# A change to a kernel

A Trainium2 kernel in raw Bass. Each change is traced through the code before it is run; then its result is given, and at the end why.

## The inputs

From the reference program:

~~~python
kernel_name = 'mk_gnn_resnorm_d2_gnn_r8_799a5f'
~~~

The reference program's inputs, by name, type and shape:

~~~text
x: float32 [6250, 48]
src: int32 [200000]
dst: int32 [200000]
edge_attr_40: float32 [200000, 40]
edge_weight: float32 [200000]
node_type_119: int32 [6250]
node_vec: float32 [6250]
L0_gnn_Wq: float32 [4, 48, 48]
L0_gnn_gq: float32 [4, 48]
L0_gnn_bq: float32 [4, 48]
L0_gnn_Wk: float32 [4, 48, 48]
L0_gnn_gk: float32 [4, 48]
L0_gnn_bk: float32 [4, 48]
L0_gnn_Wm: float32 [4, 48, 48]
L0_gnn_Wu: float32 [4, 96, 48]
L0_gnn_go: float32 [4, 48]
L0_gnn_bo: float32 [4, 48]
L0_gnn_F1W: float32 [40, 48]
L0_gnn_F1b: float32 [48]
L0_gnn_F2W: float32 [48, 48]
L0_gnn_F2b: float32 [48]
L0_gnn_gn: float32 [48]
L0_gnn_bn: float32 [48]
L0_gnn_emb: float32 [119, 32]
L0_gnn_adapt: float32 [32, 32]
~~~

## The kernel

This version passes the check below. Parts that the changes do not touch are left out, as marked.

~~~python
from contextlib import ExitStack
import concourse.bass as bass
from concourse import mybir
F32 = mybir.dt.float32
I32 = mybir.dt.int32
BF16 = mybir.dt.bfloat16
ALU = mybir.AluOpType
ACT = mybir.ActivationFunctionType
AX = mybir.AxisListType.X
P = 128
N = 6250
E = 200000
H = 48
RBF = 40
L = 4
GF = 32
NELEM = 119
NB = (N + P) // P
NN = NB * P
T = 1568
S = P * T
TC = 28
PAIRS = T // TC // 2
ROW = 44
C_CW, C_DST, C_SRC = 40, 41, 42
ST = 50
# ... lines 27 to 32 stand in the diff
CUT = 6.0
PI = 3.14159265358979
class Chain:
    def __init__(self, eng, sem, base=0):
        self.eng, self.sem, self.base, self.k = eng, sem, base, 0
    def link(self, ins):
        self.k += 1
        ins.then_inc(self.sem, 1)
        self.eng.wait_ge(self.sem, self.base + self.k)
    def end(self, ins):
        self.k += 1
        ins.then_inc(self.sem, 1)
    def last(self, per):
        assert self.k == per, (self.k, per)
def flat(ap):
    return ap.rearrange("p a b -> p (a b)")
def build(nc, a):
    root = ExitStack()
    with root:
        def sb(name, shape, dt=F32, ctx=root):
            return ctx.enter_context(nc.sbuf_tensor(name, shape, dt))
        def sem(name, ctx=root):
            return ctx.enter_context(nc.semaphore(name))
        def cleared(sems):
            with nc.Block() as block:
                @block.gpsimd
                def _(pool):
                    for s in sems:
                        nc.gpsimd.sem_clear(s)
        def two(name, ctx=root):
            return [sem(f"{name}{h}", ctx) for h in range(2)]
        bank = [root.enter_context(nc.psum_tensor(f"bank{i}", [P, 512], F32)) for i in range(8)]
        edges = nc.dram_tensor("edges_by_src", (S, ROW), F32, kind="Internal").ap()
        bydst = nc.dram_tensor("edges_by_dst", (S, 2), I32, kind="Internal").ap()
        fill = nc.dram_tensor("fill_rows", (S + NN, H), F32, kind="Internal").ap()
        state = nc.dram_tensor("state_rows", (S + P + 1, ST), F32, kind="Internal").ap()
        nodes = nc.dram_tensor("node_rows", (NN, 2 * H), F32, kind="Internal").ap()
        elems = nc.dram_tensor("element_rows", (NELEM, 2 * GF), F32, kind="Internal").ap()
        iota_f = sb("iota_f", [P, P])
        pidx = sb("pidx", [P, 1])
        ident = sb("ident", [P, P])
        ident_b = sb("ident_b", [P, P], BF16)
        before = sb("before", [P, P])
        after = sb("after", [P, P])
        ones = sb("ones", [P, P])
        iota_b = sb("iota_b", [P, P], BF16)
        count = [sb(f"count{k}", [P, NB]) for k in range(2)]
        first_i = sb("first_i", [P, NB], I32)
        last_i = [sb(f"last_i{k}", [P, NB], I32) for k in range(2)]
        zero_dma = sem("zero_dma")
        const_ready = sem("const_ready")
        const_chain = sem("const_chain")
        iota_done = sem("iota_done")
        with ExitStack() as ctx:
            iota_i = sb("iota_i", [P, P], I32, ctx)
            pidx_i = sb("pidx_i", [P, 1], I32, ctx)
            zeros = sb("zeros", [P, TC * H], F32, ctx)
            block = ctx.enter_context(nc.Block())
            @block.gpsimd
            def _(pool):
                nc.gpsimd.iota(iota_i[:, :], [[1, P]], base=0, channel_multiplier=0).then_inc(iota_done, 1)
                nc.gpsimd.iota(pidx_i[:, :], [[0, 1]], base=0, channel_multiplier=1).then_inc(iota_done, 1)
            @block.vector
            def _(dve):
                c = Chain(dve, const_chain)
                nc.vector.memset(zeros[:, :], 0.0).then_inc(const_ready, 1)
                dve.wait_ge(iota_done, 2)
                c.link(nc.vector.tensor_copy(iota_f[:, :], iota_i[:, :]))
                c.link(nc.vector.tensor_copy(pidx[:, :], pidx_i[:, :]))
                c.link(nc.vector.tensor_copy(iota_b[:, :], iota_f[:, :]))
                c.link(nc.vector.memset(ones[:, :], 1.0))
                for out, op in ((ident, ALU.is_equal), (ident_b, ALU.is_equal), (before, ALU.is_lt),
                                (after, ALU.is_gt)):
                    c.link(nc.vector.tensor_scalar(out[:, :], iota_f[:, :], pidx[:, 0:1], None, op))
            @block.sync
            def _(sp):
                sp.wait_ge(const_ready, 1)
                fill_v = fill[0:S, :].rearrange("(p t) f -> p (t f)", p=P)
                with sp.Fori(0, T // TC) as i:
                    sp.dma_start(fill_v[:, bass.ds(i * (TC * H), TC * H)], zeros[:, :]).then_inc(zero_dma, 16)
                sp.dma_start(state[S:S + P, :], zeros[:, 0:ST]).then_inc(zero_dma, 16)
                sp.dma_start(state[ZROW:ZROW + 1, :], zeros[0:1, 0:ST]).then_inc(zero_dma, 16)
                sp.wait_ge(zero_dma, 16 * (T // TC + 2))
        def sort(key):
            tag = "sd"[key]
            keys_in = a["dst_cols" if key else "src_cols"]
            other_in = a["src_cols" if key else "dst_cols"]
            with ExitStack() as sems_ctx, ExitStack() as clear_ctx, ExitStack() as ctx:
                def s_(name, shape, dt=F32):
                    return sb(f"{name}_{tag}", shape, dt, ctx)
                used = []
# ... lines 124 to 131 stand in the diff
                part_i = s_("part_i", [P, T], I32)
                lo_b = s_("lo_b", [P, T + RT], BF16)
                hi_b = s_("hi_b", [P, T + RT], BF16)
                w_all = s_("w_all", [P, T])
                w_tmp = s_("w_tmp", [P, T])
                half_pi = s_("half_pi", [P, 1])
                lo1 = [s_(f"lo1_{h}", [P, RT, P], BF16) for h in range(2)]
                hi1 = [s_(f"hi1_{h}", [P, RT, NB], BF16) for h in range(2)]
                lo1T = [s_(f"lo1T_{h}", [P, RT * P]) for h in range(2)]
                keyrow = [s_(f"keyrow_{h}", [P, RT * P], I32) for h in range(2)]
                seen = s_("seen", [P, RT + 1, NB])
                prod = s_("prod", [P, RT, NB])
# ... lines 144 to 382 stand in the diff
        sort(1)
        passes(nc, a, root, sb, sem, two, bank, (edges, bydst, fill, state, nodes, elems),
               (iota_f, pidx, ident, ones, count, first_i, last_i))
NGRP = (NB + 3) // 4
GATE_BANK = 10
def pass_sems(two, sem):
    names = ("row_landed", "fill_landed", "so_stored", "rows_used", "g_used", "qi_ready",
             "prod_done", "s_ready", "coef_ready", "v_done", "so_ready", "flags_ready", "cf_ready")
    d = {n: two(n) for n in names}
    for kind in ("init", "layer", "nbr"):
        d["g_landed", kind] = two(f"g_landed_{kind}")
        d["chain", kind] = sem(f"pass_chain_{kind}")
    return d
def passes(nc, a, root, sb, sem, two, bank, tabs, cst):
    edges, bydst, fill, state, nodes, elems = tabs
    iota_f, pidx, ident, ones, count, first_i, last_i = cst
    qnodes = nc.dram_tensor("source_rows", (NN, H), F32, kind="Internal").ap()
    NCH = T // TC
    srcf = sb("srcf", [P, T])
    same = sb("same", [P, T])
    logm = sb("logm", [P, T])
    hc = sb("hc", [P, NB, HC])
    g_all = sb("g_all", [P, 2, TC, 2 * H])
    pf_all = sb("pf_all", [P, 4, TC * H])
    x2 = g_all[:, :, :, :].rearrange("p a t f -> p (a t f)")
    sq_all = pf_all[:, :, :].rearrange("p a f -> p (a f)")
    ns = sb("ns", [P, NB, ST])
    ea = [sb(f"ea{h}", [P, TC, ROW]) for h in range(2)]
    pair_i = [sb(f"pair_i{h}", [P, TC, 2], I32) for h in range(2)]
# ... lines 412 to 459 left out
    PS = pass_sems(two, sem)
    xv96 = x2[:, 0:NB * 2 * H].rearrange("p (n f) -> p n f", f=2 * H)
    xv48 = x2[:, 0:NB * H].rearrange("p (n f) -> p n f", f=H)
    sem_rows = sem("setup_dma")
    setup_chain = sem("setup_chain")
    emb_ps = sem("emb_ps")
    emb_sb = sem("emb_sb")
    ee_dma = sem("ee_dma")
    ee_rows = sem("ee_rows")
    go, pe_go = sem("pool_go"), sem("pe_go")
    def root_site(name):
        return sem(f"var_{name}"), sem(f"std_{name}")
# ... lines 472 to 495 left out
    with ExitStack() as ctx:
# ... lines 497 to 503 left out
        block = ctx.enter_context(nc.Block())
# ... lines 505 to 522 left out
        def _(pe):
            pe.wait_ge(sem_rows, 160)
            nc.tensor.transpose(bank[0][0:GF, 0:NELEM], emb[0:NELEM, :], ident[0:NELEM, 0:NELEM]).then_inc(emb_ps, 1)
            pe.wait_ge(emb_sb, 1)
            nc.tensor.matmul(bank[1][0:NELEM, 0:GF], embT[:, 0:NELEM], adapt[:, :], start=True, stop=True
                             ).then_inc(emb_ps, 1)
        @block.gpsimd
        def _(pool):
            pool.wait_ge(ee_dma, 16)
            for j in range(NB):
                nc.gpsimd.indirect_dma_start(out=eg[:, j, :], out_offset=None, in_=elems,
                                             in_offset=bass.IndirectOffsetOnAxis(ap=typ[:, j:j + 1], axis=0)
                                             ).then_inc(ee_rows, 16)
        @block.vector
        def _(dve):
            c = Chain(dve, setup_chain)
            for h in range(2):
                for name in ("rows_used", "g_used", "qi_ready", "prod_done", "so_ready"):
                    nc.vector.sem_inc(PS[name][h], 1)
# ... lines 542 to 563 left out
    def publish(tag, run, src_rows, parts, sems):
# ... lines 565 to 568 left out
        with ExitStack() as ctx:
            block = ctx.enter_context(nc.Block())
            @block.sync
            def _(sp):
                for cols, values in parts:
                    sp.dma_start(node_v[:, :, cols], values).then_inc(table, 16)
                sp.dma_start(q_v, src_rows).then_inc(table, 16)
                sp.wait_ge(began, 16 * run + 16)
                sp.wait_ge(scattered, 16 * NB * run + 16 * NB)
                sp.dma_start(fill[0:S, :].rearrange("(p t) f -> p t f", p=P)[:, 0, :], q0[:, :]).then_inc(begun, 16)
                sp.wait_ge(begun, 16 * run + 16)
                nc.sync.sem_inc(go, 1)
            @block.gpsimd
            def _(pool):
                for j in range(NB):
                    nc.gpsimd.indirect_dma_start(
                        out=fill, out_offset=bass.IndirectOffsetOnAxis(ap=first_i[:, j:j + 1], axis=0),
                        in_=src_rows[:, j, :], in_offset=None).then_inc(scattered, 16)
                pool.wait_ge(table, 16 * n_dma * run + 16 * n_dma)
                nc.gpsimd.sem_inc(go, 1)
                nc.gpsimd.indirect_dma_start(
                    out=q0[:, :], out_offset=None, in_=qnodes,
                    in_offset=bass.IndirectOffsetOnAxis(ap=first_key[:, 0:1], axis=0)).then_inc(began, 16)
# ... lines 592 to 594 left out
    def edge_pass(kind, run):
        m = PS
        done = {"init": 0, "layer": run + 1, "nbr": L + 1}[kind]
# ... lines 598 to 829 left out
            def _(sp):
                sp.wait_ge(wanted, 1)
                sp.dma_start(prevf[1:P, :], lastf[0:P - 1, :]).then_inc(shifted, 16)
                sp.wait_ge(shifted, 16)
            @block.tensor
            def _(pe):
                pe.wait_ge(wanted, 2)
                nc.tensor.matmul(bank[0][0:H + 1, 0:P], ones[:, 0:H + 1], diag[:, :], start=True, stop=True
                                 ).then_inc(turned, 1)
# ... lines 839 to 865 left out
                def _(act):
                    act.wait_ge(chain, 2)
                    nc.scalar.activation(logm[:, :], logm[:, :], ACT.Ln)
    def finish(tag, run, key, sems):
        chain, parts, ps_ok, ex, fixed, sent, got = sems
        per = 12
# ... lines 872 to 890 left out
            def _(sp):
                sp.wait_ge(got, 16 * NB * run + 16 * NB)
                nc.sync.sem_inc(go, 1)
# ... lines 894 to 905 left out
            def _(act):
                act.wait_ge(parts, 4 * run + 2)
                nc.scalar.activation(arg[:, :], arg[:, :], ACT.Exp).then_inc(ex, 1)
                act.wait_ge(chain, per * run + 9)
                nc.scalar.activation(fa[:, :], fa[:, :], ACT.Exp).then_inc(ex, 1)
# ... lines 911 to 947 left out
        block = ctx.enter_context(nc.Block())
        @block.scalar
        def _(act):
            take_root(act, upd_root, 0, NB)
# ... lines 952 to 1015 left out
            def _(pe):
                pe.wait_ge(w_dma, 80 * l + 80)
                nc.tensor.sem_inc(pe_go, 1)
                nc.tensor.matmul(bank[4][OFF:OFF + H, 0:H], wmT[:, :], wub[:, :], start=True, stop=True
                                 ).then_inc(w_ok, 1)
                node_product(pe, None, None, l, H, wqk[:, :], 2 * H, xv96, qk_sems)
            @block.scalar
            def _(act):
                act.wait_ge(w_ok, l + 1)
                nc.scalar.copy(wu[OFF:OFF + H, :], bank[4][OFF:OFF + H, 0:H]).then_inc(w_sb, 1)
                node_product(None, act, None, l, H, None, 2 * H, xv96, qk_sems)
                take_root(act, qk_root, l, 2 * NB)
# ... lines 1028 to 1051 left out
            def _(pe):
                pe.wait_ge(lay_chain, 14 * l + 3)
                nc.tensor.sem_inc(pe_go, 1)
                node_product(pe, None, None, l, HC, wu[:, :], H, xv48, up_sems)
            @block.scalar
            def _(act):
                node_product(None, act, None, l, HC, None, H, xv48, up_sems)
                take_root(act, lay_root, l, NB)
# ... lines 1060 to 1077 left out
        block = ctx.enter_context(nc.Block())
        @block.sync
        def _(sp):
            sp.dma_start(xv48, a["x_nodes"]).then_inc(x_dma, 16)
            sp.wait_ge(mid_chain, 10)
            sp.dma_start(qnodes.rearrange("(n p) f -> p n f", p=P), xd).then_inc(r_dma, 16)
            sp.wait_ge(r_dma, 16)
        @block.scalar
        def _(act):
            take_root(act, mid_root, 0, NB)
            take_root(act, deg_root, 0, NB)
# ... lines 1089 to 1107 left out
        block = ctx.enter_context(nc.Block())
        @block.scalar
        def _(act):
            take_root(act, end_root, 0, NB)
        @block.vector
        def _(dve):
            c = Chain(dve, end_chain)
            c.link(nc.vector.tensor_tensor(xv48, ns[:, :, 0:H], xd, ALU.add))
            c.link(nc.vector.tensor_tensor(xv48, xv48, dis[:, :].unsqueeze(2).broadcast_to([P, NB, H]), ALU.mult))
            c.link(nc.vector.tensor_tensor(xv48, xv48, x1, ALU.add))
            layer_norm(c, end_root, 0, xv48, NB, sq_view(NB))
# ... lines 1119 to 1165 left out
~~~

## The check

Each version is built for the chip and then run in the instruction-level simulator with its race detector on. The run must end, and the outputs must be finite and agree with the reference within bounds. A version can fail by a data race, a semaphore race, a deadlock, NaN or inf, wrong values, a read of memory that it has not written, or a refusal by the build. The simulator fills memory that was never written with NaN and refuses most reads of bytes that still belong to an earlier tile.

## Change 1, to the kernel above

~~~diff
--- before.py
+++ after.py
@@ -27,6 +27,8 @@
 ZROW = S + P
 RT = 8
 RPAIRS = T // RT // 2
+RQ = 4
+RLOOPS = T // RT // RQ
 HC = 112
 OFF = 64
 BIG = 1e30
@@ -124,8 +126,8 @@
                 def m_(name):
                     used.append(sem(f"{name}_{tag}", sems_ctx))
                     return used[-1]
-                def mm_(name):
-                    return [m_(f"{name}{h}") for h in range(2)]
+                def mm_(name, k=2):
+                    return [m_(f"{name}{h}") for h in range(k)]
                 key_i = s_("key_i", [P, T], I32)
                 oth_i = s_("oth_i", [P, T], I32)
                 key_f = s_("key_f", [P, T])
@@ -144,239 +146,295 @@
                 junk = s_("junk", [P, P])
                 within = s_("within", [P, RT])
                 base = s_("base", [P, RT])
-                pos = [s_(f"pos_{h}", [P, RT], I32) for h in range(2)]
-                rows = [s_(f"rows_{h}", [P, RT, ROW if key == 0 else 2], F32 if key == 0 else I32)
-                        for h in range(2)]
+                pos = [s_(f"pos_{q}", [P, RT], I32) for q in range(RQ)]
+                rows = [s_(f"rows_{q}", [P, RT, ROW if key == 0 else 2], F32 if key == 0 else I32)
+                        for q in range(RQ)]
                 tot = s_("tot", [P, NB])
                 incl = s_("incl", [P, NB])
                 tmp = s_("tmp", [P, NB])
                 mask = s_("mask", [P, NB])
+                if key == 1:
+                    pairs = s_("pairs", [P, T, 2], I32)
+                    falls = s_("falls", [P, 1])
+                    unsorted_i = s_("unsorted_i", [P, 1], I32)
                 clear_ctx.callback(cleared, used)
                 loaded, prep, chain = m_("loaded"), m_("prep"), m_("chain")
                 hist_in, hist_out = mm_("hist_in"), m_("hist_out")
                 hot, hist, prefix = mm_("hot"), mm_("tile_counts"), m_("prefix")
                 seen_ok, got = mm_("seen_ok"), mm_("got")
                 turned, turned_sb = mm_("turned"), mm_("turned_sb")
-                row_dma, key_dma = mm_("row_dma"), mm_("key_dma")
-                sent = two(f"sent_{tag}")
-                keys_used, pos_ok, payload, rows_free = mm_("keys_used"), mm_("pos_ok"), mm_("payload"), mm_("rows_free")
-                go = m_("go")
+                row_dma, key_dma = mm_("row_dma", RQ), mm_("key_dma")
+                sent = [sem(f"sent_{tag}{q}") for q in range(RQ)]
+                keys_used, pos_ok = mm_("keys_used"), mm_("pos_ok", RQ)
+                payload, rows_free = mm_("payload", RQ), mm_("rows_free", RQ)
+                go, rank_chain = m_("go"), m_("rank_chain")
                 sine, wchain = m_("sine"), m_("wchain")
-                block = ctx.enter_context(nc.Block())
+                next_in, paired, falls_in = m_("next_in"), m_("paired"), m_("falls_in")
+                pairs_out = m_("pairs_out")
                 tile_counts = [bank[0], bank[1]]
                 got_ps = [bank[2], bank[3]]
                 turn_ps = [bank[4], bank[5]]
                 hist_ps = bank[6]
                 tot_ps = bank[7]
                 ea_v = a["edge_attr"].rearrange("(p t) f -> p t f", p=P)
-                @block.sync
-                def _(sp):
-                    sp.dma_start(key_i[:, :], keys_in[:, :]).then_inc(loaded, 16)
-                    sp.dma_start(oth_i[:, :], other_in[:, :]).then_inc(loaded, 16)
-                    sp.dma_start(w_tmp[:, :], a["edge_weight"][:, :]).then_inc(loaded, 16)
-                    krow = a["dst_rows" if key else "src_rows"]
-                    def load(i, h):
-                        sp.dma_start(keyrow[h][:, :],
-                                     krow[:, bass.ds((2 * i + h) * (RT * P), RT * P)].broadcast_to([P, RT * P])
-                                     ).then_inc(key_dma[h], 16)
+                def one_hot(h, c0):
+                    nc.vector.tensor_tensor(
+                        lo1[h][:, :, :], iota_b[:, :].unsqueeze(1).broadcast_to([P, RT, P]),
+                        lo_b[:, bass.ds(c0, RT)].unsqueeze(2).broadcast_to([P, RT, P]), ALU.is_equal)
+                    nc.vector.tensor_tensor(
+                        hi1[h][:, :, :], iota_b[:, 0:NB].unsqueeze(1).broadcast_to([P, RT, NB]),
+                        hi_b[:, bass.ds(c0, RT)].unsqueeze(2).broadcast_to([P, RT, NB]), ALU.is_equal
+                    ).then_inc(hist_in[h], 1)
+                with nc.Block() as block:
+                    @block.sync
+                    def _(sp):
+                        sp.dma_start(key_i[:, :], keys_in[:, :]).then_inc(loaded, 16)
+                        sp.dma_start(oth_i[:, :], other_in[:, :]).then_inc(loaded, 16)
+                        sp.dma_start(w_tmp[:, :], a["edge_weight"][:, :]).then_inc(loaded, 16)
+                        if key == 1:
+                            line = keys_in.rearrange("p t -> (p t)")
+                            last_row = (P - 1) * T
+                            sp.wait_ge(prep, 1)
+                            sp.dma_start(part_i[0:P - 1, :],
+                                         line[1:1 + last_row].rearrange("(p t) -> p t", t=T)).then_inc(next_in, 16)
+                            sp.dma_start(part_i[P - 1:P, 0:T - 1],
+                                         line[1 + last_row:S].rearrange("(p t) -> p t", p=1)).then_inc(next_in, 16)
+                            sp.wait_ge(paired, 1)
+                            sp.dma_start(bydst.rearrange("(p t) f -> p t f", p=P), pairs[:, :, :]
+                                         ).then_inc(pairs_out, 16)
+                            sp.wait_ge(pairs_out, 16)
+                    @block.scalar
+                    def _(act):
                         if key == 0:
-                            sp.dma_start(rows[h][:, :, 0:RBF], ea_v[:, bass.ds((2 * i + h) * RT, RT), :]
-                                         ).then_inc(row_dma[h], 16)
-                    for h in range(2):
-                        nc.sync.sem_inc(rows_free[h], 1)
-                        load(0, h)
-                    with sp.Fori(1, RPAIRS) as i:
+                            act.wait_ge(wchain, 9)
+                            nc.scalar.activation(w_all[:, :], w_all[:, :], ACT.Sin, bias=half_pi[:, 0:1],
+                                                 scale=-PI / CUT).then_inc(sine, 1)
+                        else:
+                            act.wait_ge(loaded, 48)
+                            nc.scalar.copy(pairs[:, :, 0], oth_i[:, :])
+                            nc.scalar.copy(pairs[:, :, 1], key_i[:, :]).then_inc(paired, 1)
+                    @block.tensor
+                    def _(pe):
+                        pe.wait_ge(prep, 1)
+                        nc.tensor.matmul(hist_ps[:, 0:NB], lo1[0][:, 0, :], hi1[0][:, 0, :], start=True, stop=False,
+                                         skip_group_check=True).then_inc(hist_out, 1)
+                        with pe.Fori(0, RPAIRS) as i:
+                            for h in range(2):
+                                pe.wait_ge(hist_in[h], i + 1)
+                                for j in range(RT):
+                                    ins = nc.tensor.matmul(hist_ps[:, 0:NB], lo1[h][:, j, :], hi1[h][:, j, :],
+                                                           start=False, stop=False, skip_group_check=True)
+                                ins.then_inc(hot[h], 1)
+                        pe.wait_ge(prep, 2)
+                        nc.tensor.matmul(hist_ps[:, 0:NB], lo1[0][:, 0, :], hi1[0][:, 0, :], start=False, stop=True,
+                                         skip_group_check=True).then_inc(hist_out, 1)
+                        pe.wait_ge(prep, 3)
+                        nc.tensor.matmul(tot_ps[:, 0:NB], ones[:, :], count[key][:, :], start=True, stop=True)
+                        nc.tensor.matmul(tot_ps[:, 64:64 + NB], after[:, :], count[key][:, :], start=True,
+                                         stop=True).then_inc(prefix, 1)
+                        if key == 1:
+                            pe.wait_ge(falls_in, 1)
+                            nc.tensor.matmul(tile_counts[0][:, 0:1], ones[:, :], falls[:, :], start=True, stop=True
+                                             ).then_inc(falls_in, 1)
+                    @block.vector
+                    def _(dve):
+                        c = Chain(dve, chain)
+                        w = Chain(dve, wchain)
+                        c.link(nc.vector.memset(half_pi[:, :], PI / 2))
+                        c.link(nc.vector.memset(lo_b[:, T:T + RT], 0.0))
+                        c.link(nc.vector.memset(hi_b[:, T:T + RT], 0.0))
+                        c.link(nc.vector.memset(lo1[0][:, 0, :], 0.0))
+                        if key == 1:
+                            c.link(nc.vector.memset(part_i[:, :], NN))
+                        nc.vector.memset(hi1[0][:, 0, :], 0.0).then_inc(prep, 1)
+                        dve.wait_ge(prep, 1)
+                        dve.wait_ge(loaded, 48)
+                        if key == 0:
+                            w.link(nc.vector.tensor_single_scalar(w_all[:, :], w_tmp[:, :], 0.5 / CUT, ALU.mult))
+                            w.link(nc.vector.tensor_copy(part_i[:, :], w_all[:, :]))
+                            w.link(nc.vector.tensor_copy(w_all[:, :], part_i[:, :]))
+                            w.link(nc.vector.scalar_tensor_tensor(w_all[:, :], w_all[:, :], -2 * CUT, w_tmp[:, :],
+                                                                  ALU.mult, ALU.add))
+                            w.link(nc.vector.scalar_tensor_tensor(w_all[:, :], w_all[:, :], -1.0, w_all[:, :],
+                                                                  ALU.mult, ALU.max))
+                            w.link(nc.vector.tensor_scalar(key_f[:, :], w_all[:, :], -1.0, 2 * CUT, ALU.mult, ALU.add))
+                            w.link(nc.vector.tensor_tensor(w_all[:, :], w_all[:, :], key_f[:, :], ALU.min))
+                            w.link(nc.vector.tensor_scalar(w_tmp[:, :], w_tmp[:, :], CUT, None, ALU.is_lt))
+                            w.link(nc.vector.tensor_scalar(w_all[:, :], w_all[:, :], 0.0, None, ALU.max))
+                        else:
+                            dve.wait_ge(next_in, 32)
+                            c.link(nc.vector.tensor_tensor(w_all[:, :], part_i[:, :], key_i[:, :], ALU.is_lt))
+                            nc.vector.tensor_reduce(falls[:, :], w_all[:, :], AX, ALU.add).then_inc(falls_in, 1)
+                            dve.wait_ge(falls_in, 2)
+                            c.link(nc.vector.tensor_copy(unsorted_i[:, :], tile_counts[0][:, 0:1]))
+                        c.link(nc.vector.tensor_copy(key_f[:, :], key_i[:, :]))
+                        c.link(nc.vector.tensor_single_scalar(part_i[:, :], key_i[:, :], P - 1, ALU.bitwise_and))
+                        c.link(nc.vector.tensor_copy(lo_b[:, 0:T], part_i[:, :]))
+                        c.link(nc.vector.tensor_single_scalar(part_i[:, :], key_i[:, :], 7, ALU.logical_shift_right))
+                        c.link(nc.vector.tensor_copy(hi_b[:, 0:T], part_i[:, :]))
+                        dve.wait_ge(hist_out, 1)
                         for h in range(2):
-                            sp.wait_ge(sent[h], 16 * RT * i)
-                            nc.sync.sem_inc(rows_free[h], 1)
-                            sp.wait_ge(keys_used[h], i)
-                            load(i, h)
-                    for h in range(2):
-                        sp.wait_ge(sent[h], 16 * RT * RPAIRS)
-                @block.scalar
-                def _(act):
-                    if key == 0:
-                        act.wait_ge(wchain, 9)
-                        nc.scalar.activation(w_all[:, :], w_all[:, :], ACT.Sin, bias=half_pi[:, 0:1],
-                                             scale=-PI / CUT).then_inc(sine, 1)
-                        act.wait_ge(wchain, 11)
-                    with act.Fori(0, RPAIRS) as i:
+                            nc.vector.sem_inc(hot[h], 1)
+                        with dve.Fori(0, RPAIRS) as i:
+                            for h in range(2):
+                                dve.wait_ge(hot[h], i + 1)
+                                one_hot(h, (2 * i + h) * RT)
+                        if key == 0:
+                            dve.wait_ge(sine, 1)
+                            w.link(nc.vector.tensor_scalar(w_all[:, :], w_all[:, :], 0.5, 0.5, ALU.mult, ALU.add))
+                            w.link(nc.vector.tensor_tensor(w_all[:, :], w_all[:, :], w_tmp[:, :], ALU.mult))
                         for h in range(2):
-                            c0 = (2 * i + h) * RT
-                            act.wait_ge(turned[h], i + 1)
-                            act.wait_ge(pos_ok[h], i + 1)
-                            nc.scalar.copy(lo1T[h][:, :], bank_bf(turn_ps[h])).then_inc(turned_sb[h], 1)
-                            act.wait_ge(rows_free[h], i + 1)
+                            dve.wait_ge(hot[h], RPAIRS + 1)
+                        c.link(nc.vector.memset(lo1[0][:, 0, :], 0.0))
+                        nc.vector.memset(hi1[0][:, 0, :], 0.0).then_inc(prep, 1)
+                        dve.wait_ge(hist_out, 2)
+                        nc.vector.tensor_copy(count[key][:, :], hist_ps[:, 0:NB]).then_inc(prep, 1)
+                        dve.wait_ge(prep, 3)
+                        dve.wait_ge(prefix, 1)
+                        c.link(nc.vector.tensor_copy(tot[:, :], tot_ps[:, 0:NB]))
+                        c.link(nc.vector.tensor_tensor_scan(incl[:, :], ones[:, 0:NB], tot[:, :], 0.0,
+                                                            ALU.mult, ALU.add))
+                        c.link(nc.vector.tensor_tensor(incl[:, :], incl[:, :], tot[:, :], ALU.subtract))
+                        c.link(nc.vector.tensor_tensor(seen[:, RT, :], incl[:, :], tot_ps[:, 64:64 + NB], ALU.add))
+                        c.link(nc.vector.tensor_single_scalar(mask[:, :], count[key][:, :], 0.0, ALU.is_gt))
+                        c.link(nc.vector.tensor_tensor(tmp[:, :], seen[:, RT, :], count[key][:, :], ALU.add))
+                        c.link(nc.vector.tensor_single_scalar(tmp[:, :], tmp[:, :], -1.0 - ZROW, ALU.add))
+                        c.link(nc.vector.tensor_tensor(tmp[:, :], tmp[:, :], mask[:, :], ALU.mult))
+                        c.link(nc.vector.tensor_single_scalar(tmp[:, :], tmp[:, :], float(ZROW), ALU.add))
+                        c.link(nc.vector.tensor_copy(last_i[key][:, :], tmp[:, :]))
+                        if key == 0:
+                            c.link(nc.vector.tensor_scalar(incl[:, :], iota_f[:, 0:NB], float(P), pidx[:, 0:1],
+                                                           ALU.mult, ALU.add))
+                            c.link(nc.vector.tensor_single_scalar(incl[:, :], incl[:, :], float(S), ALU.add))
+                            c.link(nc.vector.tensor_tensor(tmp[:, :], seen[:, RT, :], incl[:, :], ALU.subtract))
+                            c.link(nc.vector.tensor_tensor(tmp[:, :], tmp[:, :], mask[:, :], ALU.mult))
+                            c.link(nc.vector.tensor_tensor(tmp[:, :], tmp[:, :], incl[:, :], ALU.add))
+                            c.link(nc.vector.tensor_copy(first_i[:, :], tmp[:, :]))
+                def rank():
+                    with nc.Block() as block:
+                        rank_block(block)
+                def rank_block(block):
+                    @block.sync
+                    def _(sp):
+                        krow = a["dst_rows" if key else "src_rows"]
+                        def load(i, q):
+                            k = RQ * i + q
+                            sp.dma_start(keyrow[q % 2][:, :],
+                                         krow[:, bass.ds(k * (RT * P), RT * P)].broadcast_to([P, RT * P])
+                                         ).then_inc(key_dma[q % 2], 16)
                             if key == 0:
-                                act.wait_ge(row_dma[h], 16 * i + 16)
-                                nc.scalar.copy(rows[h][:, :, C_CW], w_all[:, bass.ds(c0, RT)])
-                                nc.scalar.copy(rows[h][:, :, C_DST].bitcast(I32), oth_i[:, bass.ds(c0, RT)])
-                                nc.scalar.copy(rows[h][:, :, C_SRC + 1], key_f[:, bass.ds(c0, RT)])
-                                nc.scalar.copy(rows[h][:, :, C_SRC].bitcast(I32),
-                                               key_i[:, bass.ds(c0, RT)]).then_inc(payload[h], 1)
-                            else:
-                                nc.scalar.copy(rows[h][:, :, 0], oth_i[:, bass.ds(c0, RT)])
-                                nc.scalar.copy(rows[h][:, :, 1], key_i[:, bass.ds(c0, RT)]).then_inc(payload[h], 1)
-                @block.gpsimd
-                def _(pool):
-                    out = edges if key == 0 else bydst
-                    with pool.Fori(0, RPAIRS) as i:
-                        for h in range(2):
-                            pool.wait_ge(pos_ok[h], i + 2)
-                            pool.wait_ge(payload[h], i + 1)
-                            nc.gpsimd.sem_inc(go, 1)
-                            for j in range(RT):
-                                nc.gpsimd.indirect_dma_start(
-                                    out=out[:, :], out_offset=bass.IndirectOffsetOnAxis(ap=pos[h][:, j:j + 1], axis=0),
-                                    in_=rows[h][:, j, :], in_offset=None).then_inc(sent[h], 16)
-                @block.tensor
-                def _(pe):
-                    pe.wait_ge(prep, 1)
-                    nc.tensor.matmul(hist_ps[:, 0:NB], lo1[0][:, 0, :], hi1[0][:, 0, :], start=True, stop=False,
-                                     skip_group_check=True).then_inc(hist_out, 1)
-                    with pe.Fori(0, RPAIRS) as i:
-                        for h in range(2):
-                            pe.wait_ge(hist_in[h], i + 1)
-                            for j in range(RT):
-                                ins = nc.tensor.matmul(hist_ps[:, 0:NB], lo1[h][:, j, :], hi1[h][:, j, :],
-                                                       start=False, stop=False, skip_group_check=True)
-                            ins.then_inc(hot[h], 1)
-                    pe.wait_ge(prep, 2)
-                    nc.tensor.matmul(hist_ps[:, 0:NB], lo1[0][:, 0, :], hi1[0][:, 0, :], start=False, stop=True,
-                                     skip_group_check=True).then_inc(hist_out, 1)
-                    pe.wait_ge(prep, 3)
-                    nc.tensor.matmul(tot_ps[:, 0:NB], ones[:, :], count[key][:, :], start=True, stop=True)
-                    nc.tensor.matmul(tot_ps[:, 64:64 + NB], after[:, :], count[key][:, :], start=True,
-                                     stop=True).then_inc(prefix, 1)
-                    with pe.Fori(0, RPAIRS) as i:
-                        for h in range(2):
-                            pe.wait_ge(hist_in[h], RPAIRS + i + 1)
-                            for j in range(RT):
-                                nc.tensor.transpose(bank_bf(turn_ps[h])[:, j * P:(j + 1) * P], lo1[h][:, j, :],
-                                                    ident_b[:, :])
-                            nc.tensor.matmul(tile_counts[h][:, 0:NB], lo1[h][:, 0, :], hi1[h][:, 0, :],
-                                             start=True, stop=True).then_inc(turned[h], 1)
-                            for j in range(1, RT):
-                                ins = nc.tensor.matmul(tile_counts[h][:, j * NB:(j + 1) * NB], lo1[h][:, j, :],
-                                                       hi1[h][:, j, :], start=True, stop=True)
-                            ins.then_inc(hist[h], 1)
-                            pe.wait_ge(turned_sb[h], i + 1)
-                            pe.wait_ge(seen_ok[h], i + 1)
-                            for j in range(RT):
-                                ins = nc.tensor.matmul(got_ps[h][:, j * NB:(j + 1) * NB],
-                                                       lo1T[h][:, j * P:(j + 1) * P], seen[:, j, :],
-                                                       start=True, stop=True)
-                            ins.then_inc(got[h], 1)
-                @block.vector
-                def _(dve):
-                    c = Chain(dve, chain)
-                    w = Chain(dve, wchain)
-                    for h in range(2):
-                        nc.vector.sem_inc(pos_ok[h], 1)
-                    c.link(nc.vector.memset(half_pi[:, :], PI / 2))
-                    c.link(nc.vector.memset(lo_b[:, T:T + RT], 0.0))
-                    c.link(nc.vector.memset(hi_b[:, T:T + RT], 0.0))
-                    c.link(nc.vector.memset(lo1[0][:, 0, :], 0.0))
-                    nc.vector.memset(hi1[0][:, 0, :], 0.0).then_inc(prep, 1)
-                    dve.wait_ge(prep, 1)
-                    dve.wait_ge(loaded, 48)
-                    if key == 0:
-                        w.link(nc.vector.tensor_single_scalar(w_all[:, :], w_tmp[:, :], 0.5 / CUT, ALU.mult))
-                        w.link(nc.vector.tensor_copy(part_i[:, :], w_all[:, :]))
-                        w.link(nc.vector.tensor_copy(w_all[:, :], part_i[:, :]))
-                        w.link(nc.vector.scalar_tensor_tensor(w_all[:, :], w_all[:, :], -2 * CUT, w_tmp[:, :],
-                                                              ALU.mult, ALU.add))
-                        w.link(nc.vector.scalar_tensor_tensor(w_all[:, :], w_all[:, :], -1.0, w_all[:, :],
-                                                              ALU.mult, ALU.max))
-                        w.link(nc.vector.tensor_scalar(key_f[:, :], w_all[:, :], -1.0, 2 * CUT, ALU.mult, ALU.add))
-                        w.link(nc.vector.tensor_tensor(w_all[:, :], w_all[:, :], key_f[:, :], ALU.min))
-                        w.link(nc.vector.tensor_scalar(w_tmp[:, :], w_tmp[:, :], CUT, None, ALU.is_lt))
-                        w.link(nc.vector.tensor_scalar(w_all[:, :], w_all[:, :], 0.0, None, ALU.max))
-                        dve.wait_ge(sine, 1)
-                        w.link(nc.vector.tensor_scalar(w_all[:, :], w_all[:, :], 0.5, 0.5, ALU.mult, ALU.add))
-                        w.link(nc.vector.tensor_tensor(w_all[:, :], w_all[:, :], w_tmp[:, :], ALU.mult))
-                    c.link(nc.vector.tensor_copy(key_f[:, :], key_i[:, :]))
-                    c.link(nc.vector.tensor_single_scalar(part_i[:, :], key_i[:, :], P - 1, ALU.bitwise_and))
-                    c.link(nc.vector.tensor_copy(lo_b[:, 0:T], part_i[:, :]))
-                    c.link(nc.vector.tensor_single_scalar(part_i[:, :], key_i[:, :], 7, ALU.logical_shift_right))
-                    c.link(nc.vector.tensor_copy(hi_b[:, 0:T], part_i[:, :]))
-                    dve.wait_ge(hist_out, 1)
-                    def one_hot(h, c0):
-                        nc.vector.tensor_tensor(
-                            lo1[h][:, :, :], iota_b[:, :].unsqueeze(1).broadcast_to([P, RT, P]),
-                            lo_b[:, bass.ds(c0, RT)].unsqueeze(2).broadcast_to([P, RT, P]), ALU.is_equal)
-                        nc.vector.tensor_tensor(
-                            hi1[h][:, :, :], iota_b[:, 0:NB].unsqueeze(1).broadcast_to([P, RT, NB]),
-                            hi_b[:, bass.ds(c0, RT)].unsqueeze(2).broadcast_to([P, RT, NB]), ALU.is_equal
-                        ).then_inc(hist_in[h], 1)
-                    for h in range(2):
-                        nc.vector.sem_inc(hot[h], 1)
-                    with dve.Fori(0, RPAIRS) as i:
-                        for h in range(2):
-                            dve.wait_ge(hot[h], i + 1)
-                            one_hot(h, (2 * i + h) * RT)
-                    for h in range(2):
-                        dve.wait_ge(hot[h], RPAIRS + 1)
-                    c.link(nc.vector.memset(lo1[0][:, 0, :], 0.0))
-                    nc.vector.memset(hi1[0][:, 0, :], 0.0).then_inc(prep, 1)
-                    dve.wait_ge(hist_out, 2)
-                    nc.vector.tensor_copy(count[key][:, :], hist_ps[:, 0:NB]).then_inc(prep, 1)
-                    dve.wait_ge(prefix, 1)
-                    c.link(nc.vector.tensor_copy(tot[:, :], tot_ps[:, 0:NB]))
-                    c.link(nc.vector.tensor_tensor_scan(incl[:, :], ones[:, 0:NB], tot[:, :], 0.0, ALU.mult, ALU.add))
-                    c.link(nc.vector.tensor_tensor(incl[:, :], incl[:, :], tot[:, :], ALU.subtract))
-                    c.link(nc.vector.tensor_tensor(seen[:, RT, :], incl[:, :], tot_ps[:, 64:64 + NB], ALU.add))
-                    c.link(nc.vector.tensor_single_scalar(mask[:, :], count[key][:, :], 0.0, ALU.is_gt))
-                    c.link(nc.vector.tensor_tensor(tmp[:, :], seen[:, RT, :], count[key][:, :], ALU.add))
-                    c.link(nc.vector.tensor_single_scalar(tmp[:, :], tmp[:, :], -1.0 - ZROW, ALU.add))
-                    c.link(nc.vector.tensor_tensor(tmp[:, :], tmp[:, :], mask[:, :], ALU.mult))
-                    c.link(nc.vector.tensor_single_scalar(tmp[:, :], tmp[:, :], float(ZROW), ALU.add))
-                    c.link(nc.vector.tensor_copy(last_i[key][:, :], tmp[:, :]))
-                    if key == 0:
-                        c.link(nc.vector.tensor_scalar(incl[:, :], iota_f[:, 0:NB], float(P), pidx[:, 0:1],
-                                                       ALU.mult, ALU.add))
-                        c.link(nc.vector.tensor_single_scalar(incl[:, :], incl[:, :], float(S), ALU.add))
-                        c.link(nc.vector.tensor_tensor(tmp[:, :], seen[:, RT, :], incl[:, :], ALU.subtract))
-                        c.link(nc.vector.tensor_tensor(tmp[:, :], tmp[:, :], mask[:, :], ALU.mult))
-                        c.link(nc.vector.tensor_tensor(tmp[:, :], tmp[:, :], incl[:, :], ALU.add))
-                        c.link(nc.vector.tensor_copy(first_i[:, :], tmp[:, :]))
-                    one_hot(0, 0)
-                    done = c.k
-                    per = 2 * (1 + 2 * (RT - 1) + 3)
-                    with dve.Fori(0, RPAIRS) as i:
-                        c = Chain(dve, chain, done + per * i)
-                        for h in range(2):
-                            n = i + 1
-                            dve.wait_ge(hist[h], n)
-                            dve.wait_ge(key_dma[h], 16 * n)
-                            c.link(nc.vector.tensor_copy(seen[:, 0, :], seen[:, RT, :]))
-                            for j in range(RT):
-                                add = nc.vector.tensor_tensor(seen[:, j + 1, :], seen[:, j, :],
-                                                              tile_counts[h][:, j * NB:(j + 1) * NB], ALU.add)
-                                if j == RT - 1:
-                                    add.then_inc(seen_ok[h], 1)
+                                sp.dma_start(rows[q][:, :, 0:RBF], ea_v[:, bass.ds(k * RT, RT), :]
+                                             ).then_inc(row_dma[q], 16)
+                        for q in range(RQ):
+                            nc.sync.sem_inc(rows_free[q], 1)
+                            if q >= 2:
+                                sp.wait_ge(keys_used[q % 2], q // 2)
+                            load(0, q)
+                        with sp.Fori(1, RLOOPS) as i:
+                            for q in range(RQ):
+                                sp.wait_ge(sent[q], 16 * RT * i)
+                                nc.sync.sem_inc(rows_free[q], 1)
+                                sp.wait_ge(keys_used[q % 2], (RQ // 2) * i + q // 2)
+                                load(i, q)
+                        for q in range(RQ):
+                            sp.wait_ge(sent[q], 16 * RT * RLOOPS)
+                    @block.scalar
+                    def _(act):
+                        with act.Fori(0, RLOOPS) as i:
+                            for q in range(RQ):
+                                h, n = q % 2, (RQ // 2) * i + q // 2 + 1
+                                c0 = (RQ * i + q) * RT
+                                act.wait_ge(turned[h], n)
+                                nc.scalar.copy(lo1T[h][:, :], bank_bf(turn_ps[h])).then_inc(turned_sb[h], 1)
+                                act.wait_ge(rows_free[q], i + 1)
+                                if key == 0:
+                                    act.wait_ge(row_dma[q], 16 * i + 16)
+                                    nc.scalar.copy(rows[q][:, :, C_CW], w_all[:, bass.ds(c0, RT)])
+                                    nc.scalar.copy(rows[q][:, :, C_DST].bitcast(I32), oth_i[:, bass.ds(c0, RT)])
+                                    nc.scalar.copy(rows[q][:, :, C_SRC + 1], key_f[:, bass.ds(c0, RT)])
+                                    nc.scalar.copy(rows[q][:, :, C_SRC].bitcast(I32),
+                                                   key_i[:, bass.ds(c0, RT)]).then_inc(payload[q], 1)
                                 else:
-                                    add.then_inc(chain, 1)
-                                nc.vector.scalar_tensor_tensor(
-                                    junk[:, :], keyrow[h][:, j * P:(j + 1) * P], key_f[:, bass.ds((2 * i + h) * RT + j, 1)],
-                                    before[:, :], ALU.is_equal, ALU.mult, accum_out=within[:, j:j + 1]
-                                ).then_inc(keys_used[h] if j == RT - 1 else chain, 1)
-                                if j == RT - 1:
-                                    dve.wait_ge(seen_ok[h], n)
-                                    dve.wait_ge(keys_used[h], n)
-                                else:
-                                    c.k += 2
-                                    dve.wait_ge(chain, c.base + c.k)
-                            one_hot(1 - h, (2 * i + h + 1) * RT)
-                            dve.wait_ge(got[h], n)
-                            c.link(nc.vector.tensor_tensor(
-                                prod[:, :, :], got_ps[h][:, 0:RT * NB].rearrange("p (j n) -> p j n", j=RT),
-                                hi1[h][:, :, :], ALU.mult))
-                            c.link(nc.vector.tensor_reduce(base[:, :], prod[:, :, :], AX, ALU.add))
-                            c.link(nc.vector.tensor_tensor(base[:, :], base[:, :], within[:, :], ALU.add))
-                            dve.wait_ge(rows_free[h], i + 1)
-                            nc.vector.tensor_copy(pos[h][:, :], base[:, :]).then_inc(pos_ok[h], 1)
-                        c.last(per)
+                                    nc.scalar.copy(rows[q][:, :, 0], oth_i[:, bass.ds(c0, RT)])
+                                    nc.scalar.copy(rows[q][:, :, 1], key_i[:, bass.ds(c0, RT)]
+                                                   ).then_inc(payload[q], 1)
+                    @block.gpsimd
+                    def _(pool):
+                        out = edges if key == 0 else bydst
+                        with pool.Fori(0, RLOOPS) as i:
+                            for q in range(RQ):
+                                pool.wait_ge(pos_ok[q], i + 1)
+                                pool.wait_ge(payload[q], i + 1)
+                                nc.gpsimd.sem_inc(go, 1)
+                                for j in range(RT):
+                                    nc.gpsimd.indirect_dma_start(
+                                        out=out[:, :],
+                                        out_offset=bass.IndirectOffsetOnAxis(ap=pos[q][:, j:j + 1], axis=0),
+                                        in_=rows[q][:, j, :], in_offset=None).then_inc(sent[q], 16)
+                    @block.tensor
+                    def _(pe):
+                        with pe.Fori(0, RLOOPS) as i:
+                            for q in range(RQ):
+                                h, n = q % 2, (RQ // 2) * i + q // 2 + 1
+                                pe.wait_ge(hist_in[h], RPAIRS + n)
+                                for j in range(RT):
+                                    nc.tensor.transpose(bank_bf(turn_ps[h])[:, j * P:(j + 1) * P], lo1[h][:, j, :],
+                                                        ident_b[:, :])
+                                nc.tensor.matmul(tile_counts[h][:, 0:NB], lo1[h][:, 0, :], hi1[h][:, 0, :],
+                                                 start=True, stop=True).then_inc(turned[h], 1)
+                                for j in range(1, RT):
+                                    ins = nc.tensor.matmul(tile_counts[h][:, j * NB:(j + 1) * NB], lo1[h][:, j, :],
+                                                           hi1[h][:, j, :], start=True, stop=True)
+                                ins.then_inc(hist[h], 1)
+                                pe.wait_ge(turned_sb[h], n)
+                                pe.wait_ge(seen_ok[h], n)
+                                for j in range(RT):
+                                    ins = nc.tensor.matmul(got_ps[h][:, j * NB:(j + 1) * NB],
+                                                           lo1T[h][:, j * P:(j + 1) * P], seen[:, j, :],
+                                                           start=True, stop=True)
+                                ins.then_inc(got[h], 1)
+                    @block.vector
+                    def _(dve):
+                        one_hot(0, 0)
+                        per = RQ * (1 + 2 * (RT - 1) + 3)
+                        with dve.Fori(0, RLOOPS) as i:
+                            c = Chain(dve, rank_chain, per * i)
+                            for q in range(RQ):
+                                h, n = q % 2, (RQ // 2) * i + q // 2 + 1
+                                k = RQ * i + q
+                                dve.wait_ge(hist[h], n)
+                                dve.wait_ge(key_dma[h], 16 * n)
+                                c.link(nc.vector.tensor_copy(seen[:, 0, :], seen[:, RT, :]))
+                                for j in range(RT):
+                                    add = nc.vector.tensor_tensor(seen[:, j + 1, :], seen[:, j, :],
+                                                                  tile_counts[h][:, j * NB:(j + 1) * NB], ALU.add)
+                                    add.then_inc(seen_ok[h] if j == RT - 1 else rank_chain, 1)
+                                    nc.vector.scalar_tensor_tensor(
+                                        junk[:, :], keyrow[h][:, j * P:(j + 1) * P],
+                                        key_f[:, bass.ds(k * RT + j, 1)],
+                                        before[:, :], ALU.is_equal, ALU.mult, accum_out=within[:, j:j + 1]
+                                    ).then_inc(keys_used[h] if j == RT - 1 else rank_chain, 1)
+                                    if j == RT - 1:
+                                        dve.wait_ge(seen_ok[h], n)
+                                        dve.wait_ge(keys_used[h], n)
+                                    else:
+                                        c.k += 2
+                                        dve.wait_ge(rank_chain, c.base + c.k)
+                                one_hot(1 - h, (k + 1) * RT)
+                                dve.wait_ge(got[h], n)
+                                c.link(nc.vector.tensor_tensor(
+                                    prod[:, :, :], got_ps[h][:, 0:RT * NB].rearrange("p (j n) -> p j n", j=RT),
+                                    hi1[h][:, :, :], ALU.mult))
+                                c.link(nc.vector.tensor_reduce(base[:, :], prod[:, :, :], AX, ALU.add))
+                                c.link(nc.vector.tensor_tensor(base[:, :], base[:, :], within[:, :], ALU.add))
+                                dve.wait_ge(rows_free[q], i + 1)
+                                nc.vector.tensor_copy(pos[q][:, :], base[:, :]).then_inc(pos_ok[q], 1)
+                            c.last(per)
+                if key == 0:
+                    rank()
+                else:
+                    with nc.If(nc.values_load(unsorted_i[0:1, 0:1], min_val=0, max_val=S) > 0):
+                        rank()
         def bank_bf(b):
             return b[:, :].bitcast(BF16)
         sort(0)
~~~

### Trace

1. The diff, in order.
   - Constants `RQ = 4` and `RLOOPS = T // RT // RQ` = 1568/8/4 = 49. `RPAIRS` stays 98.
   - `mm_` takes a count `k`.
   - `pos` and `rows` go from two to four buffers. For key 1 there are new tiles `pairs` [128,1568,2] I32, `falls` and `unsorted_i`.
   - Semaphores: `row_dma`, `pos_ok`, `payload`, `rows_free` and `sent` become four each. New ones are `rank_chain`, `next_in`, `paired`, `falls_in` and `pairs_out`.
   - The single block splits into a histogram block and a rank block. `one_hot` moves out of the vector body.
   - Histogram block: sync loads the keys and, for key 1, the shifted keys into `part_i`, then stores `pairs` to `bydst`. Scalar does the sine or fills `pairs`. Tensor adds a `falls` matmul into bank 0. Vector adds the comparison, the reduction and a copy to `unsorted_i`.
   - Rank block: rotation by `q` over four row buffers, `h = q % 2` for the rest. The `pos_ok` wait before the `lo1T` copy and the initial `pos_ok` increments go.
   - Key 0 always runs `rank()`. Key 1 runs it under `nc.If`.

2. Space. Key 0 has six [P,T] 4-byte tiles, 37,632 B; `lo_b`/`hi_b` 6,304 B; `lo1`, `hi1`, `lo1T` and `keyrow` 4,096 + 1,568 + 8,192 + 8,192 B; four `rows` at 1,408 B each. With the rest that is near 75 KB. Key 1 adds 12,544 B for `pairs` but its `rows` are small. These tiles leave with `ctx`. No suspicion remains.

3. Key 0, histogram block. DVE makes `wchain` links 1 to 9, and ACT waits `wchain` ≥ 9 before the sine. DVE meanwhile writes `key_f`, `part_i`, `lo_b` and `hi_b`, none of which the sine touches. `dve.wait_ge(sine, 1)` precedes the next `w_all` access. PE waits `prep` ≥ 1, then `hist_in[h]` ≥ i+1; DVE waits `hot[h]` ≥ i+1 after one seed each. After 98 trips `hot[h]` is 99 = `RPAIRS + 1`. `prep` then goes 2, 3 and `prefix` 1. Everything moves.

4. Key 0, rank, removed wait. Can ACT overwrite `lo1T[h]` while PE still reads it for the earlier `got` matmuls? ACT waits `turned[h]` ≥ n, set by a matmul issued after the `got` matmuls of n-1. The Trainium skill's TensorE page states that matmuls start and complete in program order, so those reads are over. PE overwrites `turn_ps[h]` only after `pe.wait_ge(turned_sb[h], n)` of the earlier trip. Closed.

5. Rank counts. For i=0: q=0,1,2,3 give h=0,1,0,1 and n=1,1,2,2. For i=24, q=2: n=50, k=98, c0=784. For i=48, q=3: n=98, k=195, and the following `one_hot(0, 1568)` reads columns 1568..1575, which the memsets of `lo_b[:, T:T + RT]` wrote. `hist_in[h]` is awaited at 98+n, continuing from block one. The chain takes 1+14+3 = 18 per q, 72 per trip, which equals `per`.

6. Rank buffers. `load(0, 2)` reuses `keyrow[0]` after `keys_used[0]` ≥ 1; a general load waits 2i + q//2, exactly the earlier uses of that half. So only one DMA is in flight per `key_dma[h]`. `rows[q]` is reloaded after `sent[q]` ≥ 128·i, and `pos[q]` is rewritten after `rows_free[q]` ≥ i+1, which follows the same wait. Pool waits `pos_ok[q]` ≥ i+1 with no seed, so each DMA group sees its own position. The final `sent[q]` is 6272 = 16·8·49. `tile_counts[h]` and `got_ps[h]` are refilled only after later `hist_in`/`seen_ok` increments that DVE makes after its reads. Key 0 closes.

7. Key 1, loads and pairs. `part_i` is set to NN before `prep` reaches 1, since its `c.link` waits. Sync waits `prep` ≥ 1, then loads 127·1568 elements from `line[1:...]` and the 1567-element tail; both shapes fit, leaving the last element NN. DVE waits `next_in` ≥ 32, the sum of both DMAs in full. ACT fills both columns of `pairs` after `loaded` ≥ 48, and the ACT queue is strict FIFO, so `paired` covers both copies. The store is awaited by `pairs_out` ≥ 16. Whether `keys_in` may be flattened depends on how the argument was formed in the left-out lines.

8. Key 1, the `falls_in` handshake. DVE order is:
   - `nc.vector.tensor_reduce(falls[:, :], w_all[:, :], AX, ALU.add).then_inc(falls_in, 1)`, value 1;
   - `dve.wait_ge(falls_in, 2)`;
   - only afterwards the copies to `key_f`, `lo_b` and `hi_b`, the `hot` seeds, and the `dve.Fori(0, RPAIRS)` with `one_hot`.

   Who makes the second increment? Only PE's matmul into `tile_counts[0][:, 0:1]`. Does PE reach it before it needs later DVE work?

9. PE order for key 1: `pe.wait_ge(prep, 1)` passes, the clearing matmul sets `hist_out` to 1, then the loop's first trip meets `pe.wait_ge(hist_in[0], 0 + 1)`. `hist_in[0]` is incremented only inside `one_hot(0, ...)`, which in this block stands in the DVE loop after `dve.wait_ge(falls_in, 2)`. It is 0 here: the semaphore belongs to this sort's own list. The `falls` matmul stands after the whole histogram loop, after `prep` ≥ 2, after `prep` ≥ 3 and after the prefix matmuls. So PE waits for DVE's first one-hot and DVE waits for PE's `falls` matmul.

10. Can another engine break the cycle? Sync increments `next_in` and `pairs_out`, ACT increments `paired`, and Pool has no body in this block. None touches `falls_in` or `hist_in`. The cycle is independent of the data and of timing, because neither wait is conditional on the sorted test. Sync and ACT finish and then sit at the block's end.

11. Remaining places. `nc.If(nc.values_load(unsorted_i[0:1, 0:1], ...) > 0)` reads a value copied under a chain link, after the block. Bank 0's only other user in the histogram block is DVE's copy to `unsorted_i`, which stands behind `dve.wait_ge(falls_in, 2)`, so the `falls` matmul itself would not collide. Neither is reached at run time. Whether the builder accepts the conditional block is not shown by the printed lines.

12. Weighing. Key 0 closes with no race found. In sort 1, DVE stops at `falls_in` ≥ 2 with value 1 and PE stops at `hist_in[0]` ≥ 1 with value 0, on every schedule. A builder refusal of the flattened view or of the `If` is possible but has no printed support. The forecast is a deadlock in the histogram block of `sort(1)`.

Verdict before the run: it deadlocks (chance of passing: 2 in 100).

### Result

The version deadlocked.

~~~text
DeadlockException: Deadlock detected!
simulate(): machine quiescent with 43 timeline(s) still parked — deadlock:
  core 0 I-1357: parked on SemWait { wait: SyncWait { sync_type: semaphore, id: 158, ant_name: Some("hist_in0_d"), wait_mode: sem_ge_reg, wait_value: None, wait_reg: Some("PE_tmp_1354") }, receive_overhead_ns: 29 }
  core 0 I-1403: par
~~~

## Trying a fix

Step 9 found this fault. The message's `I-1357` is parked on `hist_in0_d`, PE's first histogram wait in `sort(1)`; the text is cut at `I-1403`. With DVE's `falls_in` wait left where it is, the second `falls_in` increment must come before that loop. PE can supply it there, since bank 0 is used in this block only by this matmul and by DVE's copy of its result, which waits for it.

~~~diff
--- before.py
+++ after.py
@@ -219,4 +219,8 @@
                         nc.tensor.matmul(hist_ps[:, 0:NB], lo1[0][:, 0, :], hi1[0][:, 0, :], start=True, stop=False,
                                          skip_group_check=True).then_inc(hist_out, 1)
+                        if key == 1:
+                            pe.wait_ge(falls_in, 1)
+                            nc.tensor.matmul(tile_counts[0][:, 0:1], ones[:, :], falls[:, :], start=True, stop=True
+                                             ).then_inc(falls_in, 1)
                         with pe.Fori(0, RPAIRS) as i:
                             for h in range(2):
@@ -233,8 +237,4 @@
                         nc.tensor.matmul(tot_ps[:, 64:64 + NB], after[:, :], count[key][:, :], start=True,
                                          stop=True).then_inc(prefix, 1)
-                        if key == 1:
-                            pe.wait_ge(falls_in, 1)
-                            nc.tensor.matmul(tile_counts[0][:, 0:1], ones[:, :], falls[:, :], start=True, stop=True
-                                             ).then_inc(falls_in, 1)
                     @block.vector
                     def _(dve):
~~~

PE now waits only for the DVE reduction, which needs just the loads and `prep` at 1, so `falls_in` reaches 2 and the histogram starts. The group open in bank 6 is untouched by the bank 0 matmul, and every count stays the same. The build already accepted the flattened view and the `If`. The remaining risk is a race or wrong value in the pair store or in the conditional rank block, the latter never yet run. Chance of passing: 84 in 100.

The patched version passed the check.

The run confirms that the crossed wait is gone and that the loads, the pair store and the build of the `nc.If` stand; the patched version was not run on a chip. It does not show whether the guarded rank block ran in `sort(1)`; if it did, that block wrote `bydst` again, and the check did not test the values of the pair store. The patch cures the fault and gives up nothing of the change. Moving DVE's `falls_in` wait and its copy below its histogram loop and `prefix` wait is another place to mend.

## Why change 1 failed

The deciding rule comes from the code: two in-order streams with crossed waits cannot move, whatever the data. Before the change, DVE waited ahead of its histogram loop only on PE work that PE issued ahead of its own loop, such as `hist_out` at 1. A chip would hang as well, since each engine runs its own stream and meets the others only through semaphores.

The trace in hindsight. The forecast of the trace was right, by the real cause. Steps 8 and 9 decided it, and step 10 closed the other ways out. The recounts hold: 49 trips, 18 links per q and 72 per trip, k=195 with columns 1568 to 1575, `sent[q]` at 6272. Step 7 left the flattened `keys_in` open on left-out lines, and steps 11 and 12 left the `nc.If` open. The failing version reached simulation and the patched version keeps both, so neither is refused. Whether the `If` body ran in `sort(1)` is not shown.

To carry over. When a change adds a round trip between two engines ahead of a loop on one of them, place the partner's half on the other engine's stream and check that it stands before that engine's first wait on the loop's output.
